# A change to a kernel

A Trainium2 kernel in raw Bass. Each change is traced through the code before it is run; then its result is given, and at the end why.

## The inputs

From the reference program:

~~~python
kernel_name = 'mk_xattn_seq_d4_seqx_r8_2d69d7'
~~~

The reference program's inputs, by name, type and shape:

~~~text
x: float32 [4, 512, 128]
ctx_1024: float32 [4, 154, 128]
itok_BxS2_4_31999: int32 [4, 154]
ctxb_2048x64: float32 [4, 154, 64]
L0_xattn_A: float32 [64, 64]
L0_xattn_Bmat: float32 [128, 64]
L0_xattn_Cmat: float32 [64, 128]
L0_xattn_W_in: float32 [128, 128]
L0_xattn_b_in: float32 [128]
L0_xattn_W_qkv: float32 [384, 128]
L0_xattn_b_qkv: float32 [384]
L0_xattn_W_o: float32 [128, 128]
L0_xattn_b_o: float32 [128]
L0_xattn_W_prog: float32 [128, 64]
L0_xattn_b_prog: float32 [128]
L0_xattn_g1: float32 [128]
L0_xattn_beta1: float32 [128]
L0_xattn_g2: float32 [128]
L0_xattn_beta2: float32 [128]
L1_xattn_W_qkv: float32 [384, 128]
L1_xattn_b_qkv: float32 [384]
L1_xattn_W_o: float32 [128, 128]
L1_xattn_b_o: float32 [128]
L1_xattn_ln_gamma: float32 [128]
L1_xattn_ln_beta: float32 [128]
L2_xattn_ln1_g: float32 [128]
L2_xattn_ln1_b: float32 [128]
L2_xattn_w_qkv: float32 [384, 128]
L2_xattn_w_prj1: float32 [128, 128]
L2_xattn_b_prj1: float32 [128]
L2_xattn_ln2_g: float32 [128]
L2_xattn_ln2_b: float32 [128]
L2_xattn_w_q: float32 [128, 128]
L2_xattn_w_kv: float32 [256, 128]
L2_xattn_w_prj2: float32 [128, 128]
L2_xattn_b_prj2: float32 [128]
L2_xattn_ln3_g: float32 [128]
L2_xattn_ln3_b: float32 [128]
L2_xattn_w_fc1: float32 [512, 128]
L2_xattn_b_fc1: float32 [512]
L2_xattn_w_fc2: float32 [128, 512]
L2_xattn_b_fc2: float32 [128]
L3_xattn_ln_g: float32 [128]
L3_xattn_ln_b: float32 [128]
L3_xattn_wq: float32 [128, 1024]
L3_xattn_bq: float32 [1024]
L3_xattn_wkv: float32 [128, 2048]
L3_xattn_bkv: float32 [2048]
L3_xattn_wo: float32 [1024, 128]
L3_xattn_bo: float32 [128]
~~~

## The kernel

This version passes the check below. Parts that the changes do not touch are left out, as marked.

~~~python
from contextlib import ExitStack
import numpy as np
import concourse.bass as bass
from concourse import mybir
F32 = mybir.dt.float32
BF16 = mybir.dt.bfloat16
ACT = mybir.ActivationFunctionType
ALU = mybir.AluOpType
AXX = mybir.AxisListType.X
B, T, D = 4, 512, 128
KV, KP = 154, 160
KL = KV - 128
C = 128
NCH = T // C
TOK = B * C
S = 64
HID = 512
EPS = 1e-5
HS3 = 64
E3 = 1024
BIG = -1.0e38
QPART = (0, 0, 0, 1, 1, 2)
KPART = (0, 1, 2, 0, 1, 0)
NCOMBO = len(QPART)
TURN_EARLY = 5
NAHEAD = 2
class Layer:
    def __init__(self, name, heads, hd, own_keys=False, causal=False):
        self.name, self.heads, self.hd = name, heads, hd
        self.own_keys, self.causal = own_keys, causal
        self.packs = heads // 4
        self.wide = hd == HS3
        self.per_tile = 1 if hd == 16 else 2
    def leftover(self, c):
        return not self.own_keys and not (self.causal and c == 0)
    def units(self, c):
        out = [("left", 0, 0)] if self.leftover(c) else []
        blocks = range(c + 1) if self.own_keys else range(1)
        return out + [("full", p, k) for p in range(self.packs) for k in blocks]
    def max_banks(self, c):
        n = self.keys(c)
        per = min(512 // n, self.heads)
        return [(h, min(per, self.heads - h)) for h in range(0, self.heads, per)]
    def keys(self, c):
        if self.own_keys:
            return (c + 1) * C
        return KV if self.leftover(c) else C
    def masked_block(self, c):
        if not self.causal:
            return None
        if self.own_keys:
            return c
        return 0 if c == 0 else None
    def masked_left(self, c):
        return self.causal and not self.own_keys and c == 1
L0 = Layer("L0", 8, 16)
L1 = Layer("L1", 16, 8)
L2S = Layer("L2S", 16, 8, own_keys=True, causal=True)
L2X = Layer("L2X", 16, 8)
L3 = Layer("L3", 16, HS3, causal=True)
ORDER = [L0, L1, L2S, L2X, L3]
SPLIT_ON_VECTOR = (L0, L1)
PARAMS = [
    [("L1bq", 1), ("L0g1", 1), ("L0be1", 1), ("L0bq", 1), ("L0bk", 1),
     ("L0bv", 1), ("L0wq", 128), ("L0wk", 128), ("L0wv", 128), ("L0wo", 128), ("L0bo", 128),
     ("L0g2", 1), ("L0be2", 1), ("L0win", 128), ("L0bin", 1), ("L0bmat", S), ("L0at", S),
     ("L0cp", 128), ("L0bprog", 128)],
    [("ctxT", B * KP), ("L1bk", 1), ("L1bv", 1), ("L1wq", 128), ("L1wk", 128), ("L1wv", 128),
     ("L1wo", 128), ("L1bo", 128), ("L1g", 128), ("L1b", 128),
     ("L2g1", 1), ("L2b1", 1), ("L2g2", 1), ("L2b2", 1), ("L2g3", 1), ("L2b3", 1),
     ("L2Swq", 128), ("L2Swk", 128), ("L2Swv", 128), ("L2Swo", 128), ("L2Sbo", 128),
     ("L2Xwq", 128), ("L2Xwk", 128), ("L2Xwv", 128), ("L2Xwo", 128), ("L2Xbo", 128),
     ("fc1", HID), ("bfc1", HID // 128), ("fc2", HID), ("bfc2", 128)],
    [("L3g", 1), ("L3b", 1), ("L3wq", E3), ("L3bq", E3 // 128), ("L3wk", E3), ("L3bk", E3 // 128),
     ("L3wv", E3), ("L3bv", E3 // 128), ("L3wo", E3), ("L3bo", 128)],
    [("ident", 128)],
]
EARLY = [("ctx", B * D), ("ctxl", B * D), ("probs", B * KV)]
CONSTS = [("identb", 128), ("maxsel", 16 * 128), ("leftsel", 4 * 128), ("mask", 128), ("maskT", 128), ("maskLT", 128)]
def columns(group):
    at, out = 0, {}
    for name, n in group:
        out[name] = (at, n)
        at += n
    return out, at
class Step:
    def __init__(self, kind, args, g0, g1, mx, u, f, l, o, nm, sp, ld, ln, xd, fi, op):
        self.kind, self.args = kind, args
        self.g0, self.g1, self.mx, self.u, self.f, self.l, self.o = g0, g1, mx, u, f, l, o
        self.nm, self.sp, self.ld, self.ln, self.xd, self.fi, self.op = nm, sp, ld, ln, xd, fi, op
def make_plan():
    count = dict.fromkeys("g0 g1 mx u f l o nm sp ld ln xd fi op".split(), 0)
    plan = []
    ended = {}
    closed = [0]
    needs = {}
    fill_no = {}
    todo, urgent = [], []
    def add(kind, *args, **events):
        plan.append(Step(kind, args, **count))
        for k, n in events.items():
            count[k] += n
    def later(kind, *args, **events):
        return lambda: add(kind, *args, **events)
    def split(layer, what, i, fill):
        add("split", layer, what, i, fill_no[fill], sp=1, ld=layer.per_tile * NCOMBO)
    def norm(what, c):
        return [later("ln", what, c), later("norm", what, c, ln=1)]
    def turn(what, c):
        add("turn", what, c, g0=1)
        needs["turned"] = count["g0"]
    def project(layer, what, i, fill):
        add("project", layer, what, needs["turned"], g1=1)
        split(layer, what, i, fill)
        needs["stack", i] = count["ld"]
    def own_values(i, c):
        add("own_values", c, fill_no["own keys"], needs["turned"], g0=1)
        needs["values", i] = count["g0"]
    def front(i):
        layer, c = instances[i]
        out = [] if layer is L1 else norm("x", c)
        if layer is L2S:
            out = [out[0], None, out[1], None]
        out.append(lambda: turn(layer, c))
        if layer is not L3:
            out.append(lambda: project(layer, "q", i, "start"))
        if layer.own_keys:
            out += [lambda: project(layer, "k", i, "own keys"), lambda: own_values(i, c)]
        return out
    def project3(c, b):
        def half(h):
            add("project3", c, b, h, needs["turned"], g1=1)
            needs["queries", c, b] = count["g1"]
        return [lambda: half(0), lambda: half(1)]
    def key_prep(layer, fill):
        def keys():
            add("keys", layer, g1=2)
            split(layer, "k", 0, fill)
            needs["keys", layer.name] = count["ld"]
        return [keys]
    def value_prep(layer, fill):
        def values():
            add("values", layer, fill_no[fill], g0=2)
            needs["values", layer.name] = count["g0"]
        return [values]
    def keys3(t, half):
        add("keys3", t, half, fill_no["layer 3"], g1=1)
        needs["keys", L3.name] = count["g1"]
    def values3(b, part):
        add("values3", b, part, fill_no["layer 3"], g0=1)
        needs["values", L3.name] = count["g0"]
    def fill(name, pieces=1):
        def piece(k):
            add("fill", name, k, pieces, fi=int(k == pieces - 1))
            fill_no[name] = count["fi"]
        return [lambda k=k: piece(k) for k in range(pieces)]
    def mlp(c):
        return norm("x", c) + [lambda: turn("mlp", c), lambda: add("mlp1", c, needs["turned"], g0=2, g1=2), later("mlp2", c, g0=1, xd=1)]
    def back(layer, c):
        out = [later("back", layer, c, g0=1, xd=1)]
        if layer is L0:
            out += norm("x", c) + [lambda: turn("u", c), lambda: add("u1", needs["turned"], g1=1), later("u2", c, g0=1)]
        if layer is L1:
            out += norm("x", c) + [later("affine", c, xd=1)]
        if layer is L2X:
            out += mlp(c)
        return out
    def maxima(batch, at, n):
        i, layer, c, b = batch
        n_banks = len(layer.max_banks(c))
        for m in range(n_banks * at // n, n_banks * (at + 1) // n):
            if layer.wide:
                loads, g1 = 0, max(needs["queries", c, b], needs["keys", L3.name])
            else:
                loads, g1 = max(needs["stack", i], 0 if layer.own_keys else needs["keys", layer.name]), 0
            add("max", layer, i, c, b, m, loads, g1, mx=1)
    def negmax(batch):
        add("negmax", batch[1], batch[3], nm=1)
    def negmaxT(batch):
        add("negmaxT", *batch, g1=1)
        needs["negmax", batch[0], batch[3]] = count["g1"]
    def is_ahead(batch):
        return batch[1] is L1 and batch[2] < NAHEAD
    def attend(batch, unit, scored):
        i, layer, c, b = batch
        if unit[0] == "left":
            return
        _, p, k = unit
        last_block = k == (c if layer.own_keys else 0)
        last_pack = p == layer.packs - 1
        closes = last_block and (layer.wide or last_pack)
        opens = k == 0 and (layer.wide or p == 0)
        values = needs["values", i if layer.own_keys else layer.name]
        add("attend", layer, c, b, p, k, scored, opens, last_block, values, o=int(closes))
        if closes:
            closed[0] = scored.f + 1
        if layer.wide:
            add("weigh3", c, b, p, closed[0])
            if p % 2:
                urgent.append(later("turn3", b, p // 2, count["o"], g0=1))
            if last_pack:
                urgent.append(later("out3", c, b, g0=1, xd=1))
    def run(first, end, tasks):
        batches = [(i, *instances[i], b) for i in range(first, end) for b in range(B)]
        if not is_ahead(batches[0]):
            maxima(batches[0], 0, 1)
            negmax(batches[0])
            negmaxT(batches[0])
        held = before = None
        for n, batch in enumerate(batches):
            i, layer, c, b = batch
            following = batches[n + 1] if n + 1 < len(batches) and not is_ahead(batches[n + 1]) else None
            todo.extend(tasks(i, b))
            units = layer.units(c)
            n_units = len(units)
            spread = max(1, n_units - 2)
            turned = needs["negmax", i, b]
            for k, unit in enumerate(units):
                turn_now = following and k == n_units - 1
                if turn_now and n_units > TURN_EARLY:
                    negmaxT(following)
                add("score", layer, i, c, b, unit, turned, u=1, f=int(unit[0] == "full"), l=int(unit[0] == "left"))
                scored = plan[-1]
                if turn_now and n_units <= TURN_EARLY:
                    negmaxT(following)
                if urgent:
                    urgent.pop(0)()
                if held is not None:
                    attend(*held)
                held = (batch, unit, scored)
                if following and k < spread:
                    maxima(following, k, spread)
                    if k == spread - 1:
                        negmax(following)
                if k == 0 and before and not before[1].wide:
                    add("attended0", before[1], closed[0])
                if before and not before[1].wide:
                    if k == 1:
                        add("attended1", before[1], before[3], g0=1)
                    if k == 2:
                        add("attended2", before[1], before[3], g1=1)
                        if before[3] == B - 1:
                            first, *rest = back(before[1], before[2])
                            urgent.append(first)
                            todo.extend(rest)
                slots = (B - b) * n_units - k
                held_up = (b == 0 and k == 0) or (urgent and not layer.wide)
                for _ in range(0 if held_up else min(len(todo), max(1, -(-len(todo) // slots)))):
                    step = todo.pop(0)
                    if step:
                        step()
            if b == B - 1:
                ended[i] = count["f"]
            before = batch
        attend(*held)
        i, layer, c, b = before
        if layer.wide:
            while urgent:
                urgent.pop(0)()
        else:
            add("attended0", layer, closed[0])
            add("attended1", layer, b, g0=1)
            add("attended2", layer, b, g1=1)
            todo.extend(back(layer, c))
    def flush():
        while todo:
            step = todo.pop(0)
            if step:
                step()
    instances = [(layer, c) for layer in ORDER for c in range(NCH)]
    at = {layer.name: NCH * n for n, layer in enumerate(ORDER)}
    keys_first, queries_second, the_rest = fill("start", 3)
    todo += [keys_first] + norm("ctx", 0) + [queries_second, later("ctx_turn", 0, g0=1)]
    todo += norm("ctxl", 0) + [later("ctx_turn", 1, g0=1), the_rest, later("biases"), later("operand", L0, op=1)]
    to_stats, *to_operands = front(0)
    todo += [to_stats] + key_prep(L0, "start") + to_operands + value_prep(L0, "start")
    flush()
    def tasks0(i, b):
        probs = [later("probs")] if i == 0 and b == 1 else []
        return front(i + 1) if b == 0 and i + 1 < NCH else probs
    run(0, NCH, tasks0)
    todo += fill("layer 1") + key_prep(L1, "layer 1") + value_prep(L1, "layer 1")
    for c in range(NCH):
        if c:
            todo.append(later("states", c - 1))
            todo.append(later("state_out", c - 1, g0=1, xd=1))
        if 0 < c <= NAHEAD:
            i = at["L1"] + c - 1
            todo.append(None)
            for step in front(i):
                todo += [step, None]
            todo += [None] * 8
            for b in range(B):
                batch = (i, L1, c - 1, b)
                banks = len(L1.max_banks(c - 1))
                todo += [lambda batch=batch, m=m, n=banks: maxima(batch, m, n) for m in range(banks)]
                todo += [lambda batch=batch: negmax(batch), None, lambda batch=batch: negmaxT(batch)]
        steps = range(max(1, c * C), (c + 1) * C)
        n_tasks, done = len(todo), 0
        for t in steps:
            add("scan", t)
            while done < n_tasks * (t - steps[0] + 1) // len(steps):
                step = todo.pop(0)
                done += 1
                if step:
                    step()
    add("states", NCH - 1)
    todo.append(later("state_out", NCH - 1, g0=1, xd=1))
    flush()
    steps3 = [lambda t=t, half=half: keys3(t, half) for t in range(8) for half in range(2)] + \
        [lambda b=b, part=part: values3(b, part) for b in range(B) for part in range(3)]
    def tasks1(i, b):
        layer, c = instances[i]
        if i + 1 == at["L3"]:
            return front(i + 1) if b == B - 2 else steps3[(c - 1)::NCH - 1] if b == 0 else []
        if b > 0:
            return []
        out = [] if layer is L1 and c + 1 < NAHEAD else front(i + 1)
        if layer is L1 and c == 0:
            out += [later("late_params")]
        if layer is L1 and c == NAHEAD:
            out = fill("own keys", 6) + out
        if layer is L2S and c == 1:
            out += key_prep(L2X, "layer 1") + value_prep(L2X, "layer 1")
        if layer is L2X and c == 0:
            out += fill("layer 3", 6) + [later("operand", L3, op=1)]
        if layer is L2X and c > 0:
            for n, step in enumerate(steps3[(c - 1)::NCH - 1]):
                out.insert(min(2 * n + 1, len(out)), step)
        return out
    run(at["L1"], at["L3"], tasks1)
    to_back, *last_mlp = todo
    urgent += project3(0, 0) + [to_back] + project3(0, 1)
# ... lines 334 to 336 left out
    def tasks3(i, b):
        c = instances[i][1]
        if c == 0:
            if b < 2:
                return project3(0, b + 2) + (front(i + 1) if b == 1 else [])
            return project3(1, 0) if b == 2 else project3(1, 1) + project3(1, 2)
        out = project3(c, B - 1) if b == 0 else []
        if c == 1 and b == 0:
            out += last_mlp
        if c + 1 < NCH:
            out += front(i + 1) if b == 0 else project3(c + 1, b - 1)
        return out
# ... lines 349 to 351 left out
def build(nc, x_dram, early_dram, params_dram, consts_dram, out_dram):
    plan, total, ended = make_plan()
    ctx = ExitStack()
    def sb(name, shape, dt=F32):
        return ctx.enter_context(nc.sbuf_tensor(name, shape, dt))
    def sem(name):
        return ctx.enter_context(nc.semaphore(name))
    with ctx:
# ... lines 360 to 364 left out
        def P(name):
            for (at, _), t in zip(places, par):
                if name in at:
                    o, n = at[name]
                    return t[:, o:o + n]
            raise KeyError(name)
        def K(name):
            o, n = const_at[name]
            return con[:, o:o + n]
        X = sb("residual", [128, NCH, B, D])
        Z = sb("normed", [128, B, D])
        XT = sb("normedT", [128, TOK])
        QF = sb("projected", [128, B * KP])
        SPL = sb("parts", [128, 3, B * KP], BF16)
        QS = sb("query_stack", [128, 2, 8, TOK], BF16)
        Q3 = QS[:, :, :, :].rearrange("p a g n -> p (a g n)").bitcast(F32).rearrange("p (g n) -> p g n", g=8)
        KAW = sb("key_stack", [128, 16 * B * KP // 2])
        KA = KAW[:, :].bitcast(BF16).rearrange("p (h n) -> p h n", h=16)
        ARENA = sb("own_key_stack", [128, 16 * B * T // 2 + 64])
        KS = ARENA[:, 0:16 * B * T // 2].bitcast(BF16).rearrange("p (c h n) -> p c h n", c=NCH, h=16)
        K3 = ARENA[:, 0:16 * B * KP].rearrange("p (h n) -> p h n", h=16)
        V3L = ARENA[:, 16 * B * KP:16 * (B * KP + 260)].rearrange("p (b k n) -> p b k n", b=B, k=4)
        HT = ARENA[:, 16 * (B * KP + 260):16 * (B * KP + 260) + 4 * TOK].rearrange("p (j n) -> p j n", j=4)
        UT = ARENA[:, 0:T * B].rearrange("p (t b) -> p t b", b=B)
        ZT = ARENA[:, T * B:2 * T * B].rearrange("p (t b) -> p t b", b=B)
        SS = ARENA[:, 2 * T * B:3 * T * B].rearrange("p (b t) -> p b t", b=B)
        early_at, n_early = columns(EARLY)
        EA = ARENA[:, 3 * T * B:3 * T * B + n_early]
        def early(name):
            o, n = early_at[name]
            return EA[:, o:o + n].rearrange("p (b n) -> p b n", b=B)
        VW = sb("values", [128, B * 16 * 16 + B * 4 * 128])
        VA = VW[:, 0:B * 16 * 16].rearrange("p (b h n) -> p b h n", b=B, h=16)
        VAL = VW[:, B * 16 * 16:].rearrange("p (b k n) -> p b k n", b=B, k=4)
        CTX3 = VW[:, 0:E3]
        C3T = VW[:, E3:2 * E3].rearrange("p (t n) -> p t n", t=8)
        VAR = sb("values_arena", [128, B * 16 * 65])
        V0 = VAR[:, 0:B * 8 * 32].rearrange("p (b h n) -> p b h n", b=B, h=8)
        V0L = VAR[:, B * 8 * 32:2 * B * 8 * 32].rearrange("p (b k n) -> p b k n", b=B, k=2)
        VS = VAR[:, 0:B * NCH * 256].rearrange("p (b c h n) -> p b c h n", b=B, c=NCH, h=16)
        V3 = VAR[:, 0:B * 16 * 65].rearrange("p (b h n) -> p b h n", b=B, h=16)
        ZC = sb("normed_ctx", [128, B, KP])
        CT0, CT3 = VAR[:, 2 * B * 256:2 * B * 256 + B * KP].rearrange("p (b n) -> p b n", b=B), ZC
        PR = sb("probs", [128, 3, 512])
        PL = sb("probs_left", [128, 2, 512])
        OS = sb("attended", [128, 2, 512])
        CTK = sb("attended_tok", [128, 2, D])
        CXT = sb("attendedT", [128, TOK])
        NMX = sb("negmax", [128, 2, 16])
        NMR = sb("negmax_rest", [128, 16])
        NM3 = sb("negmax_parts", [128, 2, 128], BF16)
        NMTA = VAR[:, 3072:3072 + NAHEAD * B * C // 2].bitcast(BF16).rearrange("p (k n) -> p k n", n=C)
        NMT = sb("negmaxT", [128, 2, 128], BF16)
        REC = sb("reciprocals", [128, 16])
        ST = sb("stats", [128, B, 6])
        MV = sb("mean_var", [128, B, 2])
        RS = sb("rstd", [128, 3, B])
        PM = sb("probs_sum", [128, B])
        SB = sb("scaled_bias", [128, 16])
        parts_dram = nc.dram_tensor("parts_dram", [3, 128, B * KP], BF16).ap()
        banks = [ctx.enter_context(nc.psum_tensor(f"bank{i}", [128, 512], F32)) for i in range(8)]
# ... lines 426 to 437 left out
        split_ready, operand_ready, fills, x_done = sem("split_ready"), sem("operand_ready"), sem("fills"), sem("x_done")
        bias_ready = sem("scaled_bias_ready")
        au_ready, silu_ready, y_ready, states_ready = sem("au_ready"), sem("silu_ready"), sem("y_ready"), sem("states_ready")
        def wait(eng, s, n):
            if n > 0:
                eng.wait_ge(s, n)
        def group(name):
            return next(i for i, (at, _) in enumerate(places) if name in at)
        def last_use(layer):
            return {L0: 0, L1: ended.get(NCH - 1), L2X: ended.get(2 * NCH - 1)}[layer]
        def q_op(layer, i, h, b):
            t = h // layer.per_tile
            src = Q3[:, h // 2, :] if layer.wide else QS[:, i % 2, t, :]
            return src[:, b * C:(b + 1) * C]
        def k_op(layer, h, b, lo, n):
            if layer.wide:
                return K3[:, h, b * KP + lo:b * KP + lo + n]
            if layer.own_keys:
                return KS[:, lo // C:(lo + n) // C, h, b * C:(b + 1) * C]
            return KA[:, h, b * KP + lo:b * KP + lo + n]
        def splits_on_vector(layer):
            return layer in SPLIT_ON_VECTOR
        def negmax_turned(layer, c, b):
            return NMTA[:, c * B + b, :] if layer is L1 and c < NAHEAD else NMT[:, b % 2, :]
        def v_ops(layer):
            return {L0: (V0, V0L), L1: (VA, VAL), L2X: (VA, VAL), L3: (V3, V3L)}[layer]
        block = ctx.enter_context(nc.Block())
        @block.sync
        def _(sp):
            def load_x(c):
                sp.dma_start(X[:, c, :, :], x_dram[:, c * C:(c + 1) * C, :].rearrange("b t f -> t b f")).then_inc(x_in[c], 16)
# ... lines 469 to 519 left out
        def _(pool):
            steps = [0]
            def link(ins):
                steps[0] += 1
                ins.then_inc(pool_step, 1)
                pool.wait_ge(pool_step, steps[0])
            def put(out, value):
                link(nc.gpsimd.memset(out, value))
            def last_put(out, value, n):
                nc.gpsimd.memset(out, value).then_inc(fills, 1)
                pool.wait_ge(fills, n)
            def ones_left(t, at, width, stride):
                return [t[32 * j:32 * j + KL, :, :, j * stride + at:j * stride + at + width] for j in range(4)]
            for st in plan:
                if st.kind == "fill":
# ... lines 535 to 549 left out
                    elif name == "layer 1":
# ... lines 551 to 557 left out
                        last_put(last, 1.0, n)
                    elif name == "own keys":
                        if piece == 0:
                            pool.wait_ge(g0_full, st.g0)
# ... lines 562 to 595 left out
        def _(pe):
            def mm(out, lhsT, rhs, start=True, stop=True):
                return nc.tensor.matmul(out, lhsT, rhs, start=start, stop=stop, skip_group_check=True)
            def parameters(name):
                pe.wait_ge(par_in[group(name)], 16)
            def operand(layer):
                return P("ctxT").rearrange("p (b n) -> p b n", b=B) if layer in (L1, L2X) else CT0
            parameters("ident")
            for st in plan:
# ... lines 605 to 612 left out
                elif k == "turn":
# ... lines 614 to 618 left out
                    for b in range(B):
                        src = X[:, c, b, :] if what is L1 else Z[:, b, :]
                        ins = nc.tensor.transpose(G0[:, b * C:(b + 1) * C], src, P("ident"))
                    ins.then_inc(g0_full, 1)
                elif k == "project":
                    layer, what, turned = st.args
                    pe.wait_ge(g0_free, turned)
                    wait(pe, g1_free, st.g1)
                    parameters(f"{layer.name}w{what}")
                    mm(G1[:, :], P(f"{layer.name}w{what}"), XT[:, :]).then_inc(g1_full, 1)
                elif k == "own_values":
                    pe.wait_ge(g0_free, st.g0)
                    for b in range(B):
                        ins = mm(G0[:, b * D:(b + 1) * D], XT[:, b * C:(b + 1) * C], P("L2Swv"))
                    ins.then_inc(g0_full, 1)
                elif k == "project3":
# ... lines 635 to 641 left out
                    ins.then_inc(g1_full, 1)
                elif k == "keys":
                    layer = st.args[0]
                    wait(pe, operand_ready, st.op)
# ... lines 646 to 683 left out
                elif k == "max":
                    layer, i, c, b, m, loads, g1 = st.args
                    h0, n_h = layer.max_banks(c)[m]
                    n = layer.keys(c)
                    if m == 0:
                        wait(pe, stacked, 16 * loads)
# ... lines 690 to 692 left out
                    for h in range(h0, h0 + n_h):
# ... lines 694 to 698 left out
                        ins = mm(out, q, k_op(layer, h, b, 0, n))
                        if layer.masked_block(c) is not None:
                            ins = mm(bank[:, o + n - C:o + n], K("identb"), K("mask"), start=False)
                        elif layer.masked_left(c):
# ... lines 703 to 710 left out
                elif k == "score":
# ... lines 712 to 727 left out
                    else:
                        for j in range(4):
                            h = 4 * p + j
                            out = bank[:, j * C:(j + 1) * C]
                            keys = k_op(layer, h, b, kb * C, C)
                            mm(out, keys[:, 0, :] if layer.own_keys else keys, q_op(layer, i, h, b), stop=False)
                            if layer.masked_block(c) == kb:
                                mm(out, K("identb"), K("maskT"), start=False, stop=False)
# ... lines 736 to 845 left out
        def _(act):
            def affine_copy(out, in_, bias=None, scale=1.0):
                if bias is None:
                    return nc.scalar.activation(out, in_, ACT.Copy, scale=scale)
                return nc.scalar.activation(out, in_, ACT.Identity, bias=bias, scale=scale)
            act.wait_ge(par_in[0], 16)
            for st in plan:
                k = st.kind
                if k == "project":
                    layer, what, _ = st.args
                    act.wait_ge(g1_full, st.g1 + 1)
                    wait(act, split_ready, st.sp)
                    wait(act, g0_full, st.g0)
                    bias = None
                    if layer is L0:
                        act.wait_ge(bias_ready, 1)
                        bias = SB[:, 0:1]
                    elif layer is L1:
                        act.wait_ge(bias_ready, 1)
                        bias = SB[:, 1:2]
                    affine_copy(QF[:, 0:TOK], G1[:, :], bias, float(layer.hd) ** -0.5 if what == "q" else 1.0)\
                        .then_inc(g1_free, 1)
                elif k == "project3":
# ... lines 869 to 875 left out
                    ins.then_inc(g1_free, 1)
                elif k == "keys":
                    layer = st.args[0]
                    wait(act, split_ready, st.sp)
                    wait(act, g0_full, st.g0)
                    for half in range(2):
                        act.wait_ge(g1_full, st.g1 + half + 1)
                        affine_copy(QF[:, half * 2 * KP:(half + 1) * 2 * KP], G1[:, 0:2 * KP],
                                    None if layer is L2X else P(f"{layer.name}bk")).then_inc(g1_free, 1)
                elif k == "keys3":
                    t, half, filled = st.args
# ... lines 887 to 914 left out
                elif k == "attended2":
                    layer, b = st.args
                    act.wait_ge(g1_full, st.g1 + 1)
                    bias = P(f"{layer.name}bv") if layer in (L0, L1) else None
                    affine_copy(CXT[:, b * C:(b + 1) * C], G1[:, 0:C], bias).then_inc(g1_free, 1)
                elif k == "u1":
# ... lines 921 to 941 left out
        def _(dve):
            steps = [0]
            def link(ins):
                steps[0] += 1
                ins.then_inc(dve_step, 1)
                dve.wait_ge(dve_step, steps[0])
            def over_batches(row):
                return row.unsqueeze(1).broadcast_to([128, B, D])
            def split3(parts, x, rest):
                link(nc.vector.tensor_copy(parts[0], x))
                link(nc.vector.tensor_tensor(rest, x, parts[0], ALU.subtract))
                link(nc.vector.tensor_copy(parts[1], rest))
                return nc.vector.tensor_tensor(parts[2], rest, parts[1], ALU.subtract)
            for st in plan:
                k = st.kind
                if k == "biases":
                    dve.wait_ge(par_in[0], 16)
                    nc.vector.tensor_scalar(SB[:, 1:2], P("L1bq"), L1.hd ** -0.5, None, ALU.mult)
                    nc.vector.tensor_scalar(SB[:, 0:1], P("L0bq"), L0.hd ** -0.5, None, ALU.mult).then_inc(bias_ready, 1)
                elif k == "probs":
                    dve.wait_ge(early_in[2], 16)
                    link(nc.vector.tensor_reduce(PM[S:128, :], early("probs")[S:128, :, :], AXX, ALU.add))
                    link(nc.vector.tensor_scalar(SS[S:128, :, :], PM[S:128, :].unsqueeze(2).broadcast_to([S, B, T]),
                                                 1.0 / KV, None, ALU.mult))
                elif k == "ln":
                    what, c = st.args
# ... lines 968 to 980 left out
                    link(ins)
                    nc.vector.tensor_scalar(RS[0:p, 0, :], MV[0:p, :, 1], EPS, None, ALU.add).then_inc(var_ready, 1)
                elif k == "norm":
                    what, c = st.args
# ... lines 985 to 997 left out
                elif k == "operand":
                    layer = st.args[0]
                    g, be = ("L0g1", "L0be1") if layer is L0 else ("L3g", "L3b")
                    dve.wait_ge(g0_free, st.g0)
                    dve.wait_ge(par_in[group(g)], 16)
                    if layer is L3:
                        for t in range(8):
                            ins = nc.vector.tensor_scalar(SB[:, 2 + t:3 + t], P("L3bq")[:, t:t + 1], HS3 ** -0.5, None, ALU.mult)
                        ins.then_inc(bias_ready, 1)
                    nc.vector.tensor_scalar((CT0 if layer is L0 else CT3)[:, :, :], ZC[:, :, :], P(g), P(be), ALU.mult, ALU.add).then_inc(operand_ready, 1)
                elif k == "turn":
                    what, c = st.args
                    dve.wait_ge(g0_full, st.g0 + 1)
                    wait(dve, g1_full, st.g1)
                    if what is L1:
                        nc.vector.tensor_copy(XT[:, :], G0[:, :]).then_inc(g0_free, 1)
                    else:
                        g, be = {L0: ("L0g1", "L0be1"), "u": ("L0g2", "L0be2"), L2S: ("L2g1", "L2b1"),
                                 L2X: ("L2g2", "L2b2"), "mlp": ("L2g3", "L2b3"), L3: ("L3g", "L3b")}[what]
                        nc.vector.tensor_scalar(XT[:, :], G0[:, :], P(g), P(be), ALU.mult, ALU.add).then_inc(g0_free, 1)
                elif k == "split" and splits_on_vector(st.args[0]):
# ... lines 1019 to 1022 left out
                    split3([SPL[:, s, 0:n] for s in range(3)], QF[:, 0:n], QF[:, 0:n]).then_inc(split_ready, 1)
                elif k == "own_values":
                    c, filled, _ = st.args
                    dve.wait_ge(g0_full, st.g0 + 1)
# ... lines 1027 to 1057 left out
                elif k == "max":
                    layer, i, c, b, m, _, _ = st.args
                    h0, n_h = layer.max_banks(c)[m]
                    n = layer.keys(c)
                    dve.wait_ge(mx_full, st.mx + 1)
                    nc.vector.tensor_reduce(NMX[:, b % 2, h0:h0 + n_h],
# ... lines 1064 to 1128 left out
def kernel(**inputs):
# ... lines 1130 to 1133 left out
    def column(v):
        return np.ascontiguousarray(v.reshape(-1, 128).T)
    def row(v):
        return np.broadcast_to(v[None, :], (128, v.shape[0]))
    def cut(w, n):
        return [p.T for p in np.split(w, n, axis=0)]
    def low(v):
        return np.concatenate([v, np.zeros((128 - v.shape[0],) + v.shape[1:], f32)], axis=0)
    ctx = a["ctx_1024"]
    padded = np.concatenate([ctx, np.repeat(ctx[:, -1:], KP - KV, axis=1)], axis=1)
    w = {"ident": np.eye(128, dtype=f32),
# ... lines 1145 to 1147 left out
         "probs": np.concatenate([np.zeros((S, B * KV), f32),
                                  a["ctxb_2048x64"].transpose(2, 0, 1).reshape(S, B * KV)], axis=0)}
    l0 = lambda n: a["L0_xattn_" + n]
    w["L0wq"], w["L0wk"], w["L0wv"] = cut(l0("W_qkv"), 3)
    w["L0bq"], w["L0bk"], w["L0bv"] = (column(v) for v in np.split(l0("b_qkv"), 3))
# ... lines 1153 to 1157 left out
    w["L0bprog"] = row(l0("b_prog"))
    l1 = lambda n: a["L1_xattn_" + n]
    w["L1wq"], w["L1wk"], w["L1wv"] = cut(l1("W_qkv"), 3)
    w["L1bq"], w["L1bk"], w["L1bv"] = (column(v) for v in np.split(l1("b_qkv"), 3))
    w["L1wo"], w["L1bo"] = l1("W_o").T, row(l1("b_o"))
    w["L1g"], w["L1b"] = row(l1("ln_gamma")), row(l1("ln_beta"))
    l2 = lambda n: a["L2_xattn_" + n]
    for n in (1, 2, 3):
        w[f"L2g{n}"], w[f"L2b{n}"] = column(l2(f"ln{n}_g")), column(l2(f"ln{n}_b"))
# ... lines 1167 to 1173 left out
    w["bfc2"] = row(l2("b_fc2"))
    l3 = lambda n: a["L3_xattn_" + n]
    w["L3g"], w["L3b"] = column(l3("ln_g")), column(l3("ln_b"))
    w["L3wq"], w["L3bq"] = l3("wq"), column(l3("bq"))
# ... lines 1178 to 1181 left out
    def packed(names):
        for n, cols in names:
            assert w[n].shape == (128, cols), (n, w[n].shape)
        return np.ascontiguousarray(np.concatenate([w[n] for n, _ in names], axis=1))
# ... lines 1186 to 1190 left out
    for h in range(16):
        for part in range(3):
            maxsel[16 * part + h, h] = 1
            leftsel[16 * part + h, h // 4, h % 4] = 1
    later = (r[None, :] > q[:, None])
    left = (r[:, None] % 32 > q[None, :])
    consts = {"identb": np.eye(128), "maxsel": maxsel.reshape(128, -1), "leftsel": leftsel.reshape(128, -1),
              "mask": later * BIG, "maskT": later.T * BIG, "maskLT": left * BIG}
# ... lines 1199 to 1202 left out
    ap = {n: nc.dram_tensor(f"in_{n}", v.shape, mybir.dt.from_np(v.dtype), kind="ExternalInput").ap()
          for n, v in arrays.items()}
    out = nc.dram_tensor("out", (B, T, D), F32, kind="ExternalOutput").ap()
# ... lines 1206 to 1209 left out
~~~

## The check

Each version is built for the chip and then run in the instruction-level simulator with its race detector on. The run must end, and the outputs must be finite and agree with the reference within bounds. A version can fail by a data race, a semaphore race, a deadlock, NaN or inf, wrong values, a read of memory that it has not written, or a refusal by the build. The simulator fills memory that was never written with NaN and refuses most reads of bytes that still belong to an earlier tile.

## Change 1, to the kernel above

~~~diff
--- before.py
+++ after.py
@@ -22,6 +22,7 @@
 QPART = (0, 0, 0, 1, 1, 2)
 KPART = (0, 1, 2, 0, 1, 0)
 NCOMBO = len(QPART)
+PAUSE = 5
 TURN_EARLY = 5
 NAHEAD = 2
 class Layer:
@@ -119,13 +120,11 @@
     def front(i):
         layer, c = instances[i]
         out = [] if layer is L1 else norm("x", c)
-        if layer is L2S:
-            out = [out[0], None, out[1], None]
         out.append(lambda: turn(layer, c))
         if layer is not L3:
             out.append(lambda: project(layer, "q", i, "start"))
         if layer.own_keys:
-            out += [lambda: project(layer, "k", i, "own keys"), lambda: own_values(i, c)]
+            out += [lambda: own_values(i, c)] + [None] * PAUSE + [lambda: project(layer, "k", i, "own keys")]
         return out
     def project3(c, b):
         def half(h):
~~~

### Trace

1. The diff, hunk by hunk.
   - A new constant `PAUSE = 5`.
   - `front` no longer puts `None` after the two norm steps for L2S.
   - For layers with own keys (only L2S), the tail becomes `own_values`, five `None`, then `project k`. Touched: G0, G1, XT, QF, the DMA stacks KS and QS, VS, and the plan counts `g0`, `g1`, `sp`, `ld`, with `needs["stack", i]` and `needs["values", i]`.

2. Does removing the `None` between `ln` and `norm` break a wait? Each is still its own plan step with its `ln` count, and L0, L2X and L3 already use that adjacent pair. The `None` entries only consumed todo slots, so the handshake through `var_ready` keeps its order.

3. Does XT survive until the late `project k`? XT is written only by `turn`, and todo is a FIFO, so the next `turn` comes later in the plan. The DVE `turn` waits `wait(dve, g1_full, st.g1)`, which counts that projection. `own_values` waits `g0_free` at `st.g0`, which includes its turn. XT holds.

4. Does `own_values` find its fill number? `fill("own keys", 6)` enters todo at L1 c=2. The first L2S front enters at L1 c=3, and the todo list drains at the last unit (slots = 1). `fill_no["own keys"]` exists, and DVE receives it in the step.

5. When does `project k` run relative to the reader of its keys? `maxima` takes `needs["stack", i]` when it is emitted. That entry is set first by `project q` and raised by `project k`. The maxima for the next instance's b=0 are emitted in the current instance's b=3 from k=0 on, ahead of the todo pops of the same unit. So `project k` must be popped before b=3, k=0.

6. L1 c=3 preparing L2S c=0: 5 units, 20 slots. Front has 11 entries: ln, norm, turn, q, own_values, five `None`, k. Pops: b0 at k=1,3,4 (k=0 held up, k=2 held up by the urgent `back`), making 3. After b1 there are 8. The 11th falls at b2, k=2. That is before b=3, so this trip is safe.

7. L2S c=0 preparing c=1: units are 4·(0+1) = 4, 16 slots, and 11 entries again.
   - b0: k=0 is held up. k=1 has slots 15, ceil(11/15) = 1 pop. At k=2 L1's `back` is put in urgent and three steps (ln, norm, affine) are added: held up, todo 13. k=3 has slots 13, ceil(13/13) = 1 pop.
   - b1: lengths 12 to 9 over slots 12 to 9, one pop each, total 6.
   - b2: total 10, all five `None` consumed.
   - b3, k=0: the 11th pop, `project k`, after `maxima(following, 0, 2)` in that same unit.
   With the old list `project k` was seventh, at b2, k=0, ahead of the maxima.

8. What do the maxima see? L2S c=1 has 256 keys, 2 heads per bank and 8 banks; spread = 2. At b3, k=0 banks m=0..3 are emitted with `loads` from the q projection only. At k=1 banks m=4..7 follow. `wait(pe, stacked, 16 * loads)` stands under `if m == 0`, so nothing later in this batch waits for the k loads.

9. Reads for m=0..3: `KS[:, 0:2, h, ...]` includes block 1 without its new keys. These matmuls precede `project k` on PE, and matmuls complete in program order, as the Trainium skill's TensorE page states. The later DMA is therefore behind them via `g1_full`. Those maxima are stale, but softmax only takes them as a shift.

10. Reads for m=4..7: PE issues them after `project k`. That projection releases ACT's copy to QF, then the split (not on vector for L2S), then DMAs into KS block 1 through `split_ready`. Is there a line making PE wait for those DMAs before m=4..7? The printed waits give none: `stacked` was passed at m=0 with the smaller count. The DMA does not wait for these matmuls either. Heads 8..15 of block 1 are read while being written, unordered. The DMA page's rule is that only the full completion count means the data has landed.

11. Do the scores repeat it? For c=1, b=0 the first unit reads block 0. The next batch's m=0 then waits the full `stacked` count before the block 1 unit. That closes for scores. Lines 690 to 698 and 712 to 727 are left out, but the printed stack count is already the short one.

12. The PE read of KS block 1 against the key-stack DMA is unordered on every schedule and comes at the L2S c=0 to c=1 handover. Wrong values are secondary, since the shift cancels. No cyclic wait appeared. The forecast is a data race.

Verdict before the run: it fails with a data race (chance of passing: 4 in 100).

### Result

The version failed with a data race.

~~~text
RaceCondition: Single-core race (core 0)
WRITE(own_key_stack) without proper synchronization with prior op READ(own_key_stack) which is PE instruction #3350, but this WRITE is only synchronized with PE instructions through #3333. The current op is SDMA packets on HWDGE queue of SP (qSPDynamicHW) engines 0,1,2,3,4,5,6,7 (#152 on engine 0).
Prior Instruction I-5523 :  PE Matmult wait:S[max_scores_free]>=163 out=[dt.float32@bank0_set:[[512, 128], [1, 256]]] in=[dt.bfloat16@own_key_stack_set+4096:[[32896, 128], [8192, 2], [1, 128]], dt.bfloat16@query_stack_set+6144:[[8192, 128], [1, 128]]] start_tensor_calc=True stop_tensor_calc=True tile_size=(128, 128) tile_position=(0, 0) 
Current Instruction I-271 :  SP DMACopy wait:S[fills]>=3 out=[dt.bfloat16@own_key_stack_set+8192:[[32896, 8], [1024, 8], [1, 512]]] in=[dt.bfloat16@parts_dram_set:[[640, 8], [10240, 8], [1, 512]]] queue=qSPDynamicHW mode=Copy oob_is_err=True cce_op=AluOpType.bypass single_packet=False ant_dge_precooked=True  update:S[stack_loaded]+=16
~~~

## Trying a fix

Steps 7, 8 and 10 found it. PE #3350 reads `own_key_stack` at +4096 with query slot 1, tile 4: head 8, batch 0, bank m=4. The write at +8192 is block 1, ordered only behind #3333, `project k`. That projection must pop tenth, before b=3, k=0.

~~~diff
--- before.py
+++ after.py
@@ -23,5 +23,5 @@
 KPART = (0, 1, 2, 0, 1, 0)
 NCOMBO = len(QPART)
-PAUSE = 5
+PAUSE = 4
 TURN_EARLY = 5
 NAHEAD = 2
~~~

With four pauses `project k` is the tenth entry, popped at b2, k=3. The m=0 maxima at b3, k=0 then carry its `ld` count, so PE waits for block 1. L1 c=3 and L2S c=1 and c=2 have more slots and only gain. `own_values` stays ahead of the pauses. The margin is a single unit, and a hazard in the left-out split or stack waits, hidden by the first race, is the remaining risk. Chance of passing: 92 in 100.

The patched version passed the check.

The run confirms that with `PAUSE = 4` no race remains in the simulator; the patched version was not run on a chip. It cures the fault and gives up one of the five pauses, leaving one unit of margin. "That projection must pop tenth" is too strict: tenth is the latest safe place, and an earlier pop would also do. Reading #3333 as `project k` rests partly on left-out score lines.

## Why change 1 failed

Of the loads that a semaphore counts, a wait covers only those that its stored count includes when the waiting step is emitted. The printed `maxima` and the wait under `if m == 0` give that rule. Before the change `project k` was seventh in the list, so the m=0 count included its loads. The change made it eleventh, popped after the m=0 step, so PE read block 1 for banks 4 to 7 with nothing ordering those reads against the DMA that writes it.

The hazard exists on a chip: the Trainium skill's DMA page says the data has landed only at the full semaphore count. Harm to the outputs was not run.

The trace in hindsight. Step 7 decided it, and its count of pops holds on a recount. Steps 8 and 10 gave the rest. The message settles step 10's open side, that the DMA does not wait for these reads, which rested on left-out lines until then. The view in steps 9 and 12 that the stale shift cancels is not settled, since the race stopped the run. The patched version bears out step 5's limit: a pop one unit before b=3, k=0 is early enough.

To carry over. When a change delays or reorders entries of a todo list that is spread over slots, count the pops to each handover, and check that each step whose work a wait has to cover is emitted before the step that takes the wait's count, or that another wait covers it.
